# A change to a kernel

A Trainium2 kernel in raw Bass. Each change is traced through the code before it is run; then its result is given, and at the end why.

## The inputs

The reference program's inputs, by name, type and shape:

~~~text
x: float32 [4, 512, 512]
ctx_2048: float32 [4, 512, 512]
g_xattn: float32 [2]
g_ffn: float32 [2]
L0_xattn_w: float32 [512]
L0_xattn_u: float32 [512]
L0_ffn_w1: float32 [2048, 512]
L0_ffn_w2: float32 [2048, 512]
L0_ffn_w3: float32 [512, 2048]
L1_xattn_wq: float32 [512, 512]
L1_xattn_bq: float32 [512]
L1_xattn_wkv: float32 [1024, 512]
L1_xattn_bkv: float32 [1024]
L1_xattn_wp: float32 [512, 512]
L1_xattn_bp: float32 [512]
L1_ffn_gamma: float32 [512]
L1_ffn_W: float32 [512, 512]
~~~

## The kernel

This version passes the check below. Parts that the changes do not touch are left out, as marked.

~~~python
from contextlib import ExitStack
import concourse.bass as bass
from concourse import mybir
F32 = mybir.dt.float32
F16 = mybir.dt.float16
ALU = mybir.AluOpType
ACT = mybir.ActivationFunctionType
AX = mybir.AxisListType
P = 128
BATCH, SEQ, D = 4, 512, 512
TOK = BATCH * SEQ // P
TB = SEQ // P
DB = D // P
FF = 2048
FB = FF // P
# ... lines 16 to 18 left out
HEADS, DH = 16, 32
HG = P // DH
SCALE = DH ** -0.5
RND = 12582912.0
XUP = 1024.0
WUP = 256.0
LN_EPS = 1e-5
def up_to(eng, sem, value):
    if isinstance(value, int) and value <= 0:
        return
    eng.wait_ge(sem, value)
class Chain:
    def __init__(self, eng, sem):
        self.eng, self.sem, self.base, self.n = eng, sem, 0, 0
    def link(self, ins):
        ins.then_inc(self.sem, 1)
        self.n += 1
        self.eng.wait_ge(self.sem, self.base + self.n)
    def turn(self, per_turn, k):
        self.before, self.per_turn = self.base + self.n, per_turn
        self.base, self.n = self.before + per_turn * k, 0
    def turns_over(self, turns):
        assert self.n == self.per_turn, (self.n, self.per_turn)
        self.base, self.n = self.before + turns * self.per_turn, 0
def flamingo_kernel(nc, x, ctx_2048, g_xattn, g_ffn, w, u, w1, w2, w3, wq, bq, wkv, bkv, wp, bp, gamma, wl, out):
    stack = ExitStack()
    with stack:
# ... lines 46 to 58 left out
        X = sb("X", [P, TOK, D], F32)
        WQT = sb("WQT", [P, DB, D], F16)
        WPT = sb("WPT", [P, DB, D], F16)
        WLT = sb("WLT", [P, DB, D], F16)
        id32 = sb("id32", [P, P], F32)
        id16 = sb("id16", [P, P], F16)
# ... lines 65 to 70 left out
        W_, U_, BQ, BK = vec[:, 0:4], vec[:, 4:8], vec[:, 8:12], vec[:, 12:16]
        TG = vec[:, 16:20]
        NWP, UP = vec[:, 20:24], vec[:, 24:28]
        DEC, US, UM = vec[:, 28:32], vec[:, 32:36], vec[:, 36:40]
        ABSM, SWQP, RWQP = vec[:, 40:48], vec[:, 48:56], vec[:, 56:64]
# ... lines 76 to 79 left out
        absw = sb("absw", [P, 3, TOK], F32)
        st = sb("st", [P, TOK, 6], F32)
        mv = sb("mv", [P, TOK, 2], F32)
        rs = sb("rs", [P, TOK], F32)
# ... lines 84 to 87 left out
        A = sb("A", [P, 24576], F16)
        W1T = A[:, 0:8192].rearrange("p (k f) -> p k f", k=DB)
        W2T = A[:, 8192:16384].rearrange("p (k f) -> p k f", k=DB)
        W3T = A[:, 16384:24576].rearrange("p (k c) -> p k c", k=FB)
# ... lines 92 to 98 left out
        def part(count, dt, pat=None, **kw):
            n16 = count * (2 if dt == F32 else 1)
            a = B[:, used[0]:used[0] + n16]
            used[0] += n16
            assert used[0] <= NB, used[0]
            if dt == F32:
                a = a.bitcast(F32)
            return a.rearrange(pat, **kw) if pat else a
        WKVH = part(DB * 2 * D, F16, "p (k c) -> p k c", k=DB)
        WKVL = part(DB * 2 * D, F16, "p (k c) -> p k c", k=DB)
        CTX = part(TB * D, F32, "p (t d) -> p t d", t=TB)
        XN = part(TB * D, F32, "p (t d) -> p t d", t=TB)
        VT = part(DB * SEQ, F32, "p (k s) -> p k s", k=DB)
        CH = part(DB * SEQ, F16, "p (k s) -> p k s", k=DB)
        CL = part(DB * SEQ, F16, "p (k s) -> p k s", k=DB)
        wst = [part(3 * 512, F32, "p (w d) -> p w d", w=3) for _ in range(2)]
# ... lines 115 to 121 stand in the diff
        KHL = [part(2 * 512, F16, "p (h s) -> p h s", h=2) for _ in range(2)]
        VO = [part(512, F32) for _ in range(2)]
        ints = [XN[:, 0:2, :].rearrange("p t d -> p (t d)").bitcast(F16).rearrange("p (k d) -> p k d", k=DB),
                XN[:, 2:4, :].rearrange("p t d -> p (t d)").bitcast(F16).rearrange("p (k d) -> p k d", k=DB),
                CH]
        wl_raw = VT
        used[0] = 0
        PXN, PT, PD = part(512, F32), part(512, F32), part(512, F32)
        PHL = part(1024, F16, "p (h d) -> p h d", h=2)
        XQT = [part(1024, F16, "p (n t) -> p n t", t=P) for _ in range(2)]
# ... lines 132 to 141 left out
        PR = [A[:, 16384 + 1024 * n:16384 + 1024 * (n + 1)].bitcast(F32) for n in range(8)]
        QALL = part(2 * DB * TOK * P, F16, "p (h k s) -> p h k s", h=2, k=DB)
        LX, LI = part(D, F32), part(D, F16)
        LT = part(D, F16, "p (k t) -> p k t", k=DB)
        SXB, DIAG = part(P, F32), part(P, F32)
        QF, QB = part(D, F32, "p (k t) -> p k t", k=DB), part(D, F32, "p (k t) -> p k t", k=DB)
        QM, QSC, QR = part(4, F32), part(4, F32), part(4, F32)
        VB = part(TB * D, F32, "p (t d) -> p t d", t=TB)
        NMX = part(16, F32, "p (t j) -> p t j", t=TB)
        NHL = part(32, F16, "p (t h j) -> p t h j", t=TB, h=2)
        CT = part(512, F16)
        OT, SM = part(512, F32), part(512, F32)
        RDEN = part(16, F32)
        sc3 = part(64, F32, "p (n t) -> p n t", t=TB)
        FV, FR, ZM, ZAM, ZR, ZSC = (sc3[:, n, 0:2] for n in range(6))
        OM, OSC, OR, OST = (part(TOK, F32) for _ in range(4))
# ... lines 158 to 164 left out
        Z = part(2 * D, F32, "p (t d) -> p t d", t=2)
# ... lines 166 to 169 left out
        bank = [stack.enter_context(nc.psum_tensor(f"bank{n}", [P, 512], F32)) for n in range(8)]
        bank16 = [t[:, :].bitcast(F16) for t in bank]
        consts_set, small_in, wkv_in, wqp_in, wl_in = sem("consts_set"), sem("small_in"), sem("wkv_in"), sem("wqp_in"), sem("wl_in")
        x_in = [sem(f"x_in{b}") for b in range(BATCH)]
# ... lines 174 to 181 left out
        small_turned, small_out_act, small_out_dve = sem("small_turned"), sem("small_out_act"), sem("small_out_dve")
        vT_ps, ctx_hi, ctx_vt, ctx_lo = sem("vT_ps"), sem("ctx_hi"), sem("ctx_vt"), sem("ctx_lo")
        xn_ready, kT_ps, exp_k, exp_f, e_ready = sem("xn_ready"), sem("kT_ps"), sem("exp_k"), sem("exp_f"), sem("e_ready")
        ev_ready, ue_ready, uev_ready, scans_done = sem("ev_ready"), sem("ue_ready"), sem("uev_ready"), sem("scans_done")
        ratio_ready, y_ready, yT_ps, mixed = sem("ratio_ready"), sem("y_ready"), sem("yT_ps"), sem("mixed")
        signs, abs_done, wT_ps, wT_out = sem("signs"), sem("abs_done"), sem("wT_ps"), sem("wT_out")
        key_ps, key_f, key_hi, key_lo, val_ps, val_sb = sem("key_ps"), sem("key_f"), sem("key_hi"), sem("key_lo"), sem("val_ps"), sem("val_sb")
# ... lines 189 to 225 left out
        def batches(eng, turn_):
            turn_(0, True, False)
            with eng.Fori(1, BATCH - 1) as b:
                turn_(b, False, False)
            turn_(BATCH - 1, False, True)
        def there(u):
            return not isinstance(u, int) or u >= 0
        def following(b, g):
            return (b, g + 1) if g < DB - 1 else (b + 1, 0)
        def preceding(b, g):
            return (b, g - 1) if g else (b - 1, DB - 1)
# ... lines 237 to 240 left out
        def _(sp):
# ... lines 242 to 247 left out
            sp.dma_start(wkv_raw.rearrange("p (k d) -> p k d", d=D), tiled(wkv)).then_inc(wkv_in, 16)
            sp.dma_start(X[:, 0:TB, :], x_rows[:, 0:TB, :]).then_inc(x_in[0], 16)
            sp.dma_start(CTX, ctx_rows[0]).then_inc(ctx_in, 16)
# ... lines 251 to 253 left out
            for b in range(1, BATCH):
                sp.dma_start(X[:, TB * b:TB * b + TB, :], x_rows[:, TB * b:TB * b + TB, :]).then_inc(x_in[b], 16)
            def pieces(b, k):
# ... lines 257 to 260 left out
                else:
                    sp.wait_ge(signs, s - 1)
                    sp.wait_ge(abs_done, s - 1)
# ... lines 264 to 273 left out
            def mix(b, last):
                pieces(b, 0)
                pieces(b, 1)
                if not last:
                    sp.wait_ge(vT_ps, DB * b + DB)
                    sp.dma_start(CTX, ctx_rows[b + 1]).then_inc(ctx_in, 16)
                stores(b, 0)
                pieces(b, 2)
                stores(b, 1)
                pieces(b, 3)
                stores(b, 2)
                stores(b, 3)
# ... lines 286 to 319 left out
            def feed(b, first, last):
                for g in range(DB):
                    at_b, at_g = (b, DB - 1) if g == 0 else (b + 1, g - 1)
                    if not (first and g == 0 or last and g > 0):
                        load_kv(at_b, at_g, False)
                        load_q(at_b, at_g)
                    if not (last and g == DB - 1):
                        send_c(*following(b, g))
            batches(sp, feed)
            def store(s, live):
                if live(s - LAG):
                    u = s - LAG
                    sp.wait_ge(z_added, u + 1)
                    sp.dma_start(out_rows[:, bass.ds(u * 2, 2), :], X[:, bass.ds(u * 2, 2), :]).then_inc(out_done, 16)
# ... lines 334 to 336 left out
        def _(pool):
            step = Chain(pool, pool_step)
            for t in (id32, id16):
                step.link(nc.gpsimd.memset(t[:, :], 0.0))
                nc.gpsimd.affine_select(out=t[:, :], in_=t[:, :], compare_op=ALU.not_equal, fill=1.0, base=0,
                                        pattern=[[-1, P]], channel_multiplier=1).then_inc(consts_set, 1)
            nc.gpsimd.memset(ones[:, :], 1.0).then_inc(consts_set, 1)
            nc.gpsimd.memset(eps[:, 0:4], LN_EPS)
            nc.gpsimd.memset(eps[:, 4:8], 1e-6)
            nc.gpsimd.memset(held[:, :], 0.0)
            step.link(nc.gpsimd.memset(half[:, :], -0.5))
            nc.gpsimd.iota(IOTA, pattern=[[1, SEQ]], base=0, channel_multiplier=0,
                           allow_small_or_imprecise_dtypes=True).then_inc(consts_set, 1)
            for b in range(BATCH):
                cols = slice(TB * b, TB * b + TB)
                pool.wait_ge(stats_ready, b + 1)
# ... lines 353 to 378 stand in the diff
                        up_to(pool, k_out[k % 2], 16 * (2 * b + k // 2))
                    else:
                        pool.wait_ge(k_out[k % 2], (2 * b + k // 2) * 16)
                    nc.gpsimd.tensor_tensor(KHL[k % 2][:, 1, :], KF, KHL[k % 2][:, 0, :],
# ... lines 383 to 392 stand in the diff
                nc.gpsimd.tensor_tensor(rs1[:, 0:1], rs1[:, 0:1], half[:, 0:1], ALU.pow).then_inc(rstd2, 1)
            def prep_lo(i):
                pool.wait_ge(xhl, i + 1)
                pool.wait_ge(xhi, i + 1)
                up_to(pool, xT_ps, i)
                nc.gpsimd.tensor_tensor(PHL[:, 1, :], PD, PHL[:, 0, :], ALU.subtract).then_inc(xlo, 1)
            def lo_part(c, q):
                pool.wait_ge(d_done, c + 1)
                pool.wait_ge(hi_done, c + 1)
                up_to(pool, hT_ps, c - 1)
                nc.gpsimd.tensor_tensor(HLb[q][:, 1, :], Db[q], HLb[q][:, 0, :], ALU.subtract).then_inc(lo_done, 1)
            def q_rstd(u):
                pool.wait_ge(st3, u + 1)
                step.link(nc.gpsimd.tensor_tensor(rs1[:, 1:2], mv1[:, 1, 1:2], eps[:, 0:1], ALU.add))
                nc.gpsimd.tensor_tensor(rs1[:, 1:2], rs1[:, 1:2], half[:, 0:1], ALU.pow).then_inc(rstd3, 1)
            def q_diag(u):
                pool.wait_ge(qs3, u + 1)
                up_to(pool, sx_ps, u)
                nc.gpsimd.tensor_tensor(DIAG, id32[:, :], QSC[:, 0:1].to_broadcast([P, P]), ALU.mult).then_inc(diag3, 1)
            def q_low(u):
                pool.wait_ge(q_hi, u + 1)
                nc.gpsimd.tensor_tensor(held[:, 0:1], held[:, 1:2], held[:, 1:2], ALU.add)
                cols = bass.ds(u * P, P)
                nc.gpsimd.tensor_tensor(QALL[:, 1, :, cols], QB, QALL[:, 0, :, cols], ALU.subtract).then_inc(q_lo, 1)
# ... lines 417 to 451 left out
            with pool.Fori(0, TOK) as i:
                step.turn(1, i)
                rows = X[:, bass.ds(i, 1), :].rearrange("p a d -> p (a d)")
                step.link(nc.gpsimd.tensor_tensor(rows, rows, bp_all[:, :], ALU.add))
            step.turns_over(TOK)
            def out_step(s, live):
# ... lines 458 to 460 left out
                if live(s - 1):
                    u = s - 1
                    pool.wait_ge(ro_ready, u + 1)
                    on_both = lambda v: v[:, :].rearrange("p (a d) -> p a d", a=1).to_broadcast([P, 2, D])
                    nc.gpsimd.tensor_tensor(RO, RO, on_both(swp_all), ALU.mult).then_inc(ro_scaled, 1)
                    pool.wait_ge(ro_scaled, u + 1)
                    nc.gpsimd.tensor_tensor(held[:, 0:1], held[:, 1:2], held[:, 1:2], ALU.add)
                    rows = X[:, bass.ds(u * 2, 2), :]
                    nc.gpsimd.tensor_tensor(rows, rows, RO, ALU.add).then_inc(x3_ready, 1)
            pipeline(pool, out_step)
        @block.scalar
        def _(act):
            step = Chain(act, act_step)
            act.wait_ge(wkv_in, 16)
            nc.scalar.activation(wkv_hi, wkv_raw, ACT.Copy, scale=WUP).then_inc(wkv_hi_done, 1)
            act.wait_ge(vec_dve, 1)
            nc.scalar.activation(vec[:, 28:40], vec[:, 28:40], ACT.Exp).then_inc(vec_act, 1)
            nc.scalar.activation(TG, TG, ACT.Tanh).then_inc(vec_act, 1)
            act.wait_ge(wl_in, 16)
            nc.scalar.activation(T32[:, 2:6, :], wl_raw, ACT.Abs, accum_out=PART[:, 3:4]).then_inc(wl_sum, 1)
            for g in range(0, len(T_GROUPS), 2):
                act.wait_ge(small_turned, g + 1)
                nc.scalar.copy(turned_rows(g), bank_rows(g)).then_inc(small_out_act, 1)
            act.wait_ge(swp_ps, 1)
# ... lines 485 to 517 stand in the diff
                                         scale=1.0 / WUP).then_inc(key_f, 1)
                    act.wait_ge(key_f, s + 1)
                    if isinstance(b, int):
                        up_to(act, k_out[k % 2], 16 * (2 * b + k // 2))
# ... lines 522 to 540 stand in the diff
                up_to(act, xT_ps, i)
                nc.scalar.copy(PHL[:, 0, :], PD).then_inc(xhi, 1)
            def prep_out(i, q):
                act.wait_ge(xT_ps, i + 1)
                up_to(act, b_ps, FC * (i - 1))
                nc.scalar.copy(XQT[q].rearrange("p n t -> p (n t)"), bank16[7]).then_inc(xT_out, 1)
            def silu(c, q):
                act.wait_ge(a_ps, c + 1)
                up_to(act, h_done, c - 1)
                nc.scalar.activation(SAb[q], bank[q][:, :], ACT.Silu, scale=SA).then_inc(silu_done, 1)
# ... lines 551 to 553 left out
            def high(c, q):
                act.wait_ge(d_done, c + 1)
                up_to(act, hT_ps, c - 1)
                nc.scalar.copy(HLb[q][:, 0, :], Db[q]).then_inc(hi_done, 1)
            def turned_out(c, q):
                act.wait_ge(hT_ps, c + 1)
                up_to(act, down_ps, c - 3)
                nc.scalar.copy(HT[q].rearrange("p n t -> p (n t)"), bank16[4 + q % 2]).then_inc(hT_out, 1)
            def q_round(u):
                act.wait_ge(qs3, u + 1)
                nc.scalar.activation(LX, LX, ACT.Copy, bias=RND, scale=QR[:, 0:1]).then_inc(rnd3, 1)
            def q_operands(u):
# ... lines 566 to 568 left out
                nc.scalar.copy(LT.rearrange("p k t -> p (k t)"), bank16[7][:, 0:D])
                nc.scalar.copy(SXB, bank[7][:, D // 2:D // 2 + P]).then_inc(lt_out, 1)
            def q_bias(u):
                act.wait_ge(qf_ready, u + 1)
                up_to(act, q_lo, u)
                for k in range(DB):
                    last_ = nc.scalar.activation(QB[:, k, :], QF[:, k, :], ACT.Identity, bias=BQ[:, k:k + 1],
                                                 scale=SWQP[:, k:k + 1])
                last_.then_inc(qb_ready, 1)
                act.wait_ge(qb_ready, u + 1)
                nc.scalar.copy(QALL[:, 0, :, bass.ds(u * P, P)], QB).then_inc(q_hi, 1)
# ... lines 580 to 621 left out
            def c_out(b, g):
# ... lines 623 to 625 left out
                nc.scalar.copy(CT[0:8, :], bank16[4][0:8, 0:512]).then_inc(ct_ready, 1)
            def ot_out(b, g):
# ... lines 628 to 630 left out
                nc.scalar.copy(OT, bank[6][:, :]).then_inc(ot_ready, 1)
            def attend(b, first, last):
                for g in range(DB):
                    n = b * DB + g
                    for t in range(TB):
# ... lines 636 to 638 left out
                        for j in range(HG):
# ... lines 640 to 642 left out
                            nc.scalar.activation(PR[(HG * t + j) % 8], bank[2 + j % 2][:, :], ACT.Exp,
                                                 scale=SCALE).then_inc(exp_done, 1)
# ... lines 645 to 647 left out
            def out_step(s, live):
# ... lines 649 to 653 left out
                if live(s - 1):
                    act.wait_ge(w_ps, s)
                    up_to(act, x3_ready, s - 1)
                    for t in range(2):
                        last = nc.scalar.activation(RO[:, t, :], bank[t][:, :], ACT.Copy,
                                                    scale=OST[:, bass.ds((s - 1) * 2 + t, 1)])
                    last.then_inc(ro_ready, 1)
                if live(s - 3):
                    act.wait_ge(zi_ps, s - 2)
                    up_to(act, z_ps, s - 3)
                    nc.scalar.copy(ZT.rearrange("p n t -> p (n t)"), bank16[5]).then_inc(zt_out, 1)
                if live(s):
                    act.wait_ge(oi_ps, s + 1)
                    up_to(act, w_ps, s)
                    nc.scalar.copy(OIT.rearrange("p n t -> p (n t)"), bank16[4]).then_inc(oit_out, 1)
# ... lines 669 to 676 left out
        def _(pe):
            mm, turn = nc.tensor.matmul, nc.tensor.transpose
            pe.wait_ge(consts_set, 4)
            pe.wait_ge(small_in, 16 * NSMALL)
            turn(bank[6][:, 0:4 * DB], vrows[:, :], id32[0:4 * DB, 0:4 * DB]).then_inc(vec_ps, 1)
            for g, (src, _, n) in enumerate(T_GROUPS):
# ... lines 683 to 688 left out
                if g >= 4:
                    pe.wait_ge(small_out_act if g % 2 == 0 else small_out_dve, (g - 4) // 2 + 1)
                if g == 12:
                    pass
                rows = src.rearrange("p (t k d) -> p t k d", k=DB, d=P)
                for t in range(2):
                    for k in range(DB):
                        last = turn(bank16[g % 4][:, (DB * t + k) * P:(DB * t + k + 1) * P], rows[:, 2 * n + t, k, :],
                                    id16[:, :])
                last.then_inc(small_turned, 1)
                if g == 7:
                    pe.wait_ge(wl_sum, 1)
                    pe.wait_ge(vec_dve, 1)
                    mm(bank[6][:, 0:1], ones[:, :], PART[:, 3:4], start=True, stop=True).then_inc(wl_mean_ps, 1)
            pe.wait_ge(swp_diag, 1)
# ... lines 704 to 717 stand in the diff
                    pe.wait_ge(ctx_in, (b + 1) * 16)
                for k in range(DB):
                    s = b * DB + k
# ... lines 721 to 764 stand in the diff
            def x_turn(i):
                pe.wait_ge(xlo, i + 1)
                up_to(pe, xT_out, i)
                for h in range(2):
                    for k in range(DB):
                        last = turn(bank16[7][:, (DB * h + k) * P:(DB * h + k + 1) * P], PHL[:, h, k * P:k * P + P],
                                    id16[:, :])
                last.then_inc(xT_ps, 1)
            def up(i, j, a, c):
                if j == 0:
                    pe.wait_ge(xT_out, i + 1)
                q = j % 2
                for n, (wt, ready) in enumerate(((W1T, a_ps), (W2T, b_ps))):
# ... lines 778 to 781 left out
                    for m in range(2 * DB):
                        last = mm(bank[2 * n + q][:, :], XQT[a][:, m, :], wt[:, m % DB, j * 512:j * 512 + 512],
                                  start=(m == 0), stop=(m == 2 * DB - 1))
                    last.then_inc(ready, 1)
            def h_turn(c, q):
                pe.wait_ge(lo_done, c + 1)
                up_to(pe, hT_out, c - 1)
                for h in range(2):
                    for k in range(DB):
                        last = turn(bank16[4 + q][:, (DB * h + k) * P:(DB * h + k + 1) * P],
                                    HLb[q][:, h, k * P:k * P + P], id16[:, :])
# ... lines 793 to 801 left out
            def q_turn(u):
# ... lines 803 to 806 left out
                mm(bank[7][:, D // 2:D // 2 + P], ones[:, :], DIAG, start=True, stop=True).then_inc(sx_ps, 1)
            def q_project(u):
                pe.wait_ge(lt_out, u + 1)
                for k in range(DB):
                    for j in range(DB):
                        last_ = mm(bank[7][:, k * P:k * P + P], WQT[:, j, k * P:k * P + P], LT[:, j, :],
                                   start=(j == 0), stop=(j == DB - 1))
                last_.then_inc(qp_ps, 1)
# ... lines 815 to 853 left out
            def rows(b, g, n):
# ... lines 855 to 861 left out
            def c_turn(b, g):
# ... lines 863 to 865 left out
                for t in range(TB):
                    last_ = turn(bank16[4][0:8, t * P:t * P + P], NHL[:, t, :, :].rearrange("p h j -> p (h j)"), id16[:, :])
                last_.then_inc(c_ps, 1)
# ... lines 869 to 875 left out
            def weigh(b, g, t, what):
# ... lines 877 to 881 left out
                for j in range(HG):
                    lhs = VB[:, t, (HG * g + j) * DH:(HG * g + j + 1) * DH] if what == 0 else ones[:, 0:DH]
                    last_ = mm(bank[6 + what][DH * j:DH * j + DH, :], lhs, PR[(HG * t + j) % 8],
                               start=(t == 0), stop=(t == TB - 1))
                last_.then_inc((pv_half, pv_tile)[what], 1)
            def o_turn(b, g, final=False):
# ... lines 888 to 890 left out
                for t in range(TB):
                    last_ = turn(bank[5][:, t * P:t * P + P], OT[:, t * P:t * P + P], id32[:, :])
                last_.then_inc(o_ps, 1)
                pe.wait_ge(sm_ready, n + 1)
                pe.wait_ge(ct_ready, n + (1 if final else 2))
                for t in range(TB):
                    last_ = turn(bank[4][:, t * P:t * P + P], SM[:, t * P:t * P + P], id32[:, :])
                last_.then_inc(s_ps, 1)
# ... lines 899 to 936 left out
            pe.wait_ge(row_max, 16 * DB * BATCH)
            pe.wait_ge(exp_done, 16 * DB * BATCH)
            pe.wait_ge(den_ready, DB * BATCH)
            pe.wait_ge(o_norm, DB * BATCH)
            def turn_pair(to, src, done):
                for t in range(2):
                    for k in range(DB):
                        last_ = turn(to[:, (DB * t + k) * P:(DB * t + k + 1) * P], src[:, t, k * P:k * P + P], id16[:, :])
                last_.then_inc(done, 1)
            def project(first_bank, src, wt, done):
                for t in range(2):
                    for k in range(DB):
                        last_ = mm(bank[first_bank + t][:, :], src[:, DB * t + k, :], wt[:, k, :],
                                   start=(k == 0), stop=(k == DB - 1))
                last_.then_inc(done, 1)
# ... lines 952 to 971 left out
        def _(dve):
            step = Chain(dve, dve_step)
            link = step.link
            ts, tt, stt = nc.vector.tensor_scalar, nc.vector.tensor_tensor, nc.vector.scalar_tensor_tensor
            reduce, recip = nc.vector.tensor_reduce, nc.vector.reciprocal
# ... lines 977 to 983 left out
            ts(UM, UP, 0.0, None, ALU.min).then_inc(vec_dve, 1)
# ... lines 985 to 987 left out
            stt(wkv_lo, wkv_raw, WUP, wkv_hi, ALU.mult, ALU.subtract).then_inc(wkv_lo_done, 1)
# ... lines 989 to 996 left out
            def small_out(g):
                dve.wait_ge(small_turned, g + 1)
                nc.vector.tensor_copy(turned_rows(g), bank_rows(g)).then_inc(small_out_dve, 1)
# ... lines 1000 to 1005 left out
            link(recip(RWQP, SWQP))
            for n, raw in enumerate((wq_raw, wp_raw)):
                for k in range(DB):
                    last = ts(raw[:, k, :], raw[:, k, :], RWQP[:, 4 * n + k:4 * n + k + 1], RND, ALU.mult, ALU.add)
                link(last)
                ts(ints[n], raw, RND, 127.0, ALU.subtract, ALU.min).then_inc(ints_done, 1)
# ... lines 1012 to 1014 left out
            link(ts(LSC, bank[6][:, 0:1], 1.0 / (D * D), 1e-5, ALU.mult, ALU.add))
            link(recip(WS, LSC))
            dve.wait_ge(wl_sum, 1)
            link(ts(wl_raw, wl_raw, WS, RND, ALU.mult, ALU.add))
            link(ts(wl_raw, wl_raw, RND, -1.0, ALU.subtract, ALU.max))
            ts(ints[2], wl_raw, 1.0, None, ALU.min).then_inc(ints_done, 1)
            dve.wait_ge(consts_set, 4)
            diag = T32[:, 2, :].rearrange("p (k r) -> p k r", k=DB)
            for k in range(DB):
                last = ts(diag[:, k, :], id32[:, :], SWQP[:, 4 + k:5 + k], None, ALU.mult)
            last.then_inc(swp_diag, 1)
            for b in range(1, BATCH):
                dve.wait_ge(x_in[b], 16)
                for t in range(TB):
                    last = nc.vector.bn_stats(st[:, TB * b + t, :], X[:, TB * b + t, :])
                link(last)
                for t in range(TB):
                    last = nc.vector.bn_aggr(mv[:, TB * b + t, :], st[:, TB * b + t, :])
                last.then_inc(stats_ready, 1)
            small_out(9)
            small_out(11)
            small_out(13)
# ... lines 1037 to 1062 stand in the diff
                    nc.vector.tensor_tensor_scan(SUMW, DEC[:, k:k + 1].to_broadcast([P, SEQ]), E[k % 2], 0.0,
                                                 ALU.mult, ALU.add)
                    dve.wait_ge(ev_ready, s + 1)
# ... lines 1066 to 1091 stand in the diff
            link(ts(MEAN[:, 0:3], bank[7][:, 0:3], 1.0 / (FF * D), 1e-30, ALU.mult, ALU.max))
            link(tt(C3, MEAN[:, 0:1], MEAN[:, 1:2], ALU.mult))
            link(ts(TMPS, C3, 8.0, None, ALU.mult))
            link(recip(EPSH, TMPS))
            link(ts(EPSH, EPSH, LN_EPS / 127.0, None, ALU.mult))
            link(tt(C3, TMPS, MEAN[:, 2:3], ALU.mult))
            link(tt(C3, C3, TG[:, 2:3], ALU.mult))
            link(ts(TMPS, MEAN[:, 0:1], 8.0 * XUP, None, ALU.mult))
            link(recip(C2, TMPS))
            link(ts(SA, MEAN[:, 0:1], 1.0 / XUP, None, ALU.mult))
            dve.wait_ge(mixed, 4 * BATCH)
            dve.wait_ge(key_lo, 4 * BATCH)
# ... lines 1104 to 1106 left out
            dve.wait_ge(wT_out, 4 * BATCH)
            link(ts(TMPS, MEAN[:, 0:1], 1.0, None, ALU.mult))
            ts(TMPS, MEAN[:, 0:1], 1.0, None, ALU.mult).then_inc(ff_scales, 1)
            dve.wait_ge(ff_scales, 1)
            grouped = lambda a: a.rearrange("p (g e) -> p g e", g=NG)
            spread = lambda n: gsm[:, n, :].rearrange("p (g e) -> p g e", e=1).to_broadcast([P, NG, GS])
            def prep_stats(i):
                nc.vector.memset(held[:, 3:4], 0.0)
                link(nc.vector.bn_stats(st1[:, 0, :], X[:, bass.ds(i, 1), :].rearrange("p a d -> p (a d)")))
                nc.vector.memset(held[:, 2:3], 0.0)
                nc.vector.bn_aggr(mv1[:, 0, :], st1[:, 0, :]).then_inc(st2, 1)
            def prep_quant(i):
                dve.wait_ge(rstd2, i + 1)
                link(ts(PXN, X[:, bass.ds(i, 1), :].rearrange("p a d -> p (a d)"), mv1[:, 0, 0:1], rs1[:, 0:1],
                        ALU.subtract, ALU.mult))
                link(reduce(gsm[:, 4, :], grouped(PXN), AX.X, ALU.max, apply_absolute_value=True))
# ... lines 1123 to 1129 left out
            def hidden(c, q):
                dve.wait_ge(b_ps, c + 1)
                dve.wait_ge(silu_done, c + 1)
                stt(Hb[q], bank[2 + q][:, :], C2, SAb[q], ALU.mult, ALU.mult).then_inc(h_done, 1)
# ... lines 1134 to 1138 left out
            def scaled(c, q):
                dve.wait_ge(u_done, c + 1)
                up_to(dve, lo_done, c - 1)
                stt(grouped(Db[q]), grouped(Tb[q]), RND, spread(1), ALU.subtract, ALU.mult).then_inc(d_done, 1)
            def residual(i):
                if isinstance(i, int):
                    dve.wait_ge(down_ps, FC * (i + 1))
                else:
                    dve.wait_ge(down_ps, (i + 1) * FC)
                rows = X[:, bass.ds(i, 1), :].rearrange("p a d -> p (a d)")
                stt(rows, bank[6][:, :], C3, rows, ALU.mult, ALU.add).then_inc(down_read, 1)
# ... lines 1150 to 1154 left out
            def q_norm(u):
# ... lines 1156 to 1162 left out
                recip(QR[:, 0:1], QSC[:, 0:1]).then_inc(qs3, 1)
            def q_ints(u):
                dve.wait_ge(rnd3, u + 1)
                up_to(dve, sx_ps, u)
                ts(LI, LX, RND, 127.0, ALU.subtract, ALU.min).then_inc(li3, 1)
            def q_full(u):
                dve.wait_ge(qp_ps, u + 1)
                up_to(dve, q_hi, u)
                tt(QF, bank[7][:, :].rearrange("p (k t) -> p k t", k=DB),
                   SXB.rearrange("p (a t) -> p a t", a=1).to_broadcast([P, DB, P]), ALU.mult).then_inc(qf_ready, 1)
# ... lines 1173 to 1219 left out
            ts(LSC, LSC, TG[:, 3:4], None, ALU.mult).then_inc(area_free, 1)
# ... lines 1221 to 1225 left out
            def maxima(b, g, n):
# ... lines 1227 to 1229 left out
                reduce(NMX[:, t, j:j + 1], bank[n % 2][:, :], AX.X, ALU.max, negate=True).then_inc(row_max, 1)
            def max_parts(b, g):
# ... lines 1232 to 1234 left out
                tt(NHL[:, :, 1, :], NMX, NHL[:, :, 0, :], ALU.subtract).then_inc(c_parts, 1)
# ... lines 1236 to 1240 left out
            def normalize(b, g):
                n = b * DB + g
                dve.wait_ge(s_ps, n + 1)
                recip(RDEN, bank[4][:, 0:512:DH]).then_inc(den_ready, 1)
# ... lines 1245 to 1279 left out
            dve.wait_ge(o_norm, DB * BATCH)
# ... lines 1281 to 1283 left out
            ts(OST, OSC, TG[:, 1:2], None, ALU.mult).then_inc(osc_ready, 1)
            pair = lambda a, u: a[:, bass.ds(u * 2, 2), :]
            row = lambda u, t: flat(X[:, bass.ds(u * 2 + t, 1), :])
            def o_ints(u):
                dve.wait_ge(o_rounded, u + 1)
                up_to(dve, oi_ps, u)
                ts(OI, pair(OALL, u), RND, 127.0, ALU.subtract, ALU.min).then_inc(oi_ready, 1)
            def z_stats(u):
                dve.wait_ge(x3_ready, u + 1)
                nc.vector.memset(held[:, 3:4], 0.0)
                for t in range(2):
                    last_ = nc.vector.bn_stats(st1[:, t, :], row(u, t))
                link(last_)
                nc.vector.memset(held[:, 2:3], 0.0)
                for t in range(2):
                    last_ = nc.vector.bn_aggr(mv1[:, t, :], st1[:, t, :])
                link(last_)
                ts(FV, mv1[:, 0:2, 1], 1.0 + 1e-6, 1e-6 * LN_EPS, ALU.mult, ALU.add).then_inc(st4, 1)
            def z_scales(u):
                dve.wait_ge(f_ready, u + 1)
                up_to(dve, zi_ready, u)
                for t in range(2):
                    last_ = stt(Z[:, t, :], row(u, t), mv1[:, t, 0:1], gam_all[:, :], ALU.subtract, ALU.mult)
# ... lines 1307 to 1311 left out
                stt(ZR, ZR, 127.0, FR, ALU.mult, ALU.mult).then_inc(zs_ready, 1)
            def z_ints(u):
                dve.wait_ge(z_rounded, u + 1)
                up_to(dve, zi_ps, u)
                ts(ZI, Z, RND, 127.0, ALU.subtract, ALU.min).then_inc(zi_ready, 1)
            def z_add(u):
                dve.wait_ge(z_ps, u + 1)
                for t in range(2):
                    last_ = stt(row(u, t), bank[2 + t][:, :], ZSC[:, t:t + 1], row(u, t), ALU.mult, ALU.add)
                last_.then_inc(z_added, 1)
# ... lines 1322 to 1361 left out
~~~

## The check

Each version is built for the chip and then run in the instruction-level simulator with its race detector on. The run must end, and the outputs must be finite and agree with the reference within bounds. A version can fail by a data race, a semaphore race, a deadlock, NaN or inf, wrong values, a read of memory that it has not written, or a refusal by the build. The simulator fills memory that was never written with NaN and refuses most reads of bytes that still belong to an earlier tile.

## Change 1, to the kernel above

~~~diff
--- before.py
+++ after.py
@@ -115,7 +115,8 @@
         wsg = part(3 * 512, F16, "p (w d) -> p w d", w=3)
         T32 = part(10 * 512, F32, "p (n s) -> p n s", n=10)
         E = [T32[:, 0, :], T32[:, 1, :]]
-        ER, FT, EV, SUMW, SUMV, IOTA, UE, UEV = (T32[:, n, :] for n in range(2, 10))
+        ER, FT, EV, SUMW, SUMV, IOTA, UE0, UEV = (T32[:, n, :] for n in range(2, 10))
+        UE = [UE0, part(512, F32)]
         YT = part(512, F32)
         JUNK = part(512, F32)
         KF = part(512, F32)
@@ -353,26 +354,35 @@
                 step.link(nc.gpsimd.tensor_scalar(rs[:, cols], mv[:, cols, 1], 1.0, LN_EPS, ALU.mult, ALU.add))
                 nc.gpsimd.tensor_tensor(rs[:, cols], rs[:, cols], half[:, cols], ALU.pow).then_inc(rstd_ready, 1)
             pool.wait_ge(vec_act, 2)
-            def mix(b):
+            def low_context(b, k):
+                s = b * DB + k
+                pool.wait_ge(ctx_hi, s + 1)
+                pool.wait_ge(ctx_vt, s + 1)
+                if k == 0:
+                    up_to(pool, val_ps, DB * b)
+                nc.gpsimd.tensor_tensor(CL[:, k, :], VT[:, k, :], CH[:, k, :], ALU.subtract).then_inc(ctx_lo, 1)
+            def weights(b, k):
+                s = b * DB + k
+                pool.wait_ge(exp_k, s + 1)
+                pool.wait_ge(exp_f, s + 1)
+                up_to(pool, scans_done, s - 1)
+                up_to(pool, ue_ready, s)
+                nc.gpsimd.tensor_tensor(E[k % 2], ER, FT, ALU.mult).then_inc(e_ready, 1)
+                pool.wait_ge(e_ready, s + 1)
+                up_to(pool, y_ready, s - 1)
+                nc.gpsimd.tensor_tensor(UE[k % 2], E[k % 2], UM[:, k:k + 1].to_broadcast([P, SEQ]),
+                                        ALU.mult).then_inc(ue_ready, 1)
+            def mix(b, first, last):
                 for k in range(DB):
                     s = b * DB + k
-                    pool.wait_ge(ctx_hi, s + 1)
-                    pool.wait_ge(ctx_vt, s + 1)
+                    pool.wait_ge(ev_ready, s + 1)
+                    up_to(pool, y_ready, s)
+                    nc.gpsimd.tensor_tensor(UEV, EV, UM[:, k:k + 1].to_broadcast([P, SEQ]), ALU.mult).then_inc(uev_ready, 1)
                     if k == 0:
-                        up_to(pool, val_ps, DB * b)
-                    nc.gpsimd.tensor_tensor(CL[:, k, :], VT[:, k, :], CH[:, k, :], ALU.subtract).then_inc(ctx_lo, 1)
-                for k in range(DB):
-                    s = b * DB + k
-                    pool.wait_ge(exp_k, s + 1)
-                    pool.wait_ge(exp_f, s + 1)
-                    up_to(pool, scans_done, s - 1)
-                    up_to(pool, ue_ready, s)
-                    nc.gpsimd.tensor_tensor(E[k % 2], ER, FT, ALU.mult).then_inc(e_ready, 1)
-                    pool.wait_ge(e_ready, s + 1)
-                    up_to(pool, y_ready, s)
-                    nc.gpsimd.tensor_tensor(UE, E[k % 2], UM[:, k:k + 1].to_broadcast([P, SEQ]), ALU.mult).then_inc(ue_ready, 1)
-                    pool.wait_ge(ev_ready, s + 1)
-                    nc.gpsimd.tensor_tensor(UEV, EV, UM[:, k:k + 1].to_broadcast([P, SEQ]), ALU.mult).then_inc(uev_ready, 1)
+                        low_context(b, 2)
+                        low_context(b, 3)
+                    if not (last and k == DB - 1):
+                        weights(*following(b, k))
                     pool.wait_ge(key_f, s + 1)
                     pool.wait_ge(key_hi, s + 1)
                     if isinstance(b, int):
@@ -383,10 +393,14 @@
                                             ALU.subtract).then_inc(key_lo, 1)
                     pool.wait_ge(ratio_ready, s + 1)
                     up_to(pool, yT_ps, s)
-                    nc.gpsimd.tensor_tensor(YT, UEV, UE, ALU.mult).then_inc(y_ready, 1)
-            mix(0)
-            with pool.Fori(1, BATCH) as b:
-                mix(b)
+                    nc.gpsimd.tensor_tensor(YT, UEV, UE[k % 2], ALU.mult).then_inc(y_ready, 1)
+                    if k == DB - 1 and not last:
+                        low_context(b + 1, 0)
+                        low_context(b + 1, 1)
+            low_context(0, 0)
+            low_context(0, 1)
+            weights(0, 0)
+            batches(pool, mix)
             def prep(i):
                 pool.wait_ge(st2, i + 1)
                 step.link(nc.gpsimd.tensor_tensor(rs1[:, 0:1], mv1[:, 0, 1:2], eps[:, 0:1], ALU.add))
@@ -485,33 +499,39 @@
             nc.scalar.copy(swp_all[:, :], bank[7][:, :]).then_inc(small_out_act, 1)
             act.wait_ge(vec_act, 2)
             act.wait_ge(consts_set, 4)
-            def mix(b):
+            def high_context(b):
                 for k in range(DB):
-                    s = b * DB + k
-                    act.wait_ge(vT_ps, s + 1)
+                    act.wait_ge(vT_ps, b * DB + k + 1)
                     if k == 0:
                         up_to(act, val_ps, DB * b)
                     nc.scalar.copy(CH[:, k, :], bank[1 + k % 2][:, :]).then_inc(ctx_hi, 1)
+            def exponentials(b, k):
+                s = b * DB + k
+                act.wait_ge(kT_ps, s + 1)
+                up_to(act, e_ready, s)
+                nc.scalar.activation(ER, bank[0][:, :], ACT.Exp).then_inc(exp_k, 1)
+                nc.scalar.activation(FT, IOTA, ACT.Exp, scale=NWP[:, k:k + 1]).then_inc(exp_f, 1)
+            def weights_out(b, k):
+                s = b * DB + k
+                act.wait_ge(wT_ps, s + 1)
+                rows = bass.ds(s * P, P)
+                nc.scalar.copy(W1T[:, :, rows], bank16[4][:, 0:512].rearrange("p (k r) -> p k r", k=DB))
+                nc.scalar.copy(W2T[:, :, rows], bank16[4][:, 512:1024].rearrange("p (k r) -> p k r", k=DB))
+                nc.scalar.copy(W3T[:, DB * k:DB * k + DB, bass.ds(b * P, P)],
+                               bank16[5][:, 0:512].rearrange("p (k r) -> p k r", k=DB)).then_inc(wT_out, 1)
+            def mix(b, first, last):
                 for k in range(DB):
                     s = b * DB + k
-                    act.wait_ge(kT_ps, s + 1)
-                    up_to(act, e_ready, s)
-                    nc.scalar.activation(ER, bank[0][:, :], ACT.Exp).then_inc(exp_k, 1)
-                    nc.scalar.activation(FT, IOTA, ACT.Exp, scale=NWP[:, k:k + 1]).then_inc(exp_f, 1)
+                    if not (last and k == DB - 1):
+                        exponentials(*following(b, k))
                     if isinstance(b, int):
                         up_to(act, piece_in[k % 2], 48 * (2 * b + k // 2 + 1))
                     else:
                         act.wait_ge(piece_in[k % 2], (2 * b + k // 2 + 1) * 48)
                     up_to(act, wT_ps, s)
                     nc.scalar.activation(wsg, wst[k % 2], ACT.Sign).then_inc(signs, 1)
-                    up_to(act, abs_done, s)
-                    for n in range(3):
-                        ins = nc.scalar.activation(JUNK, wst[k % 2][:, n, :], ACT.Abs,
-                                                   accum_out=absw[:, n, bass.ds(s, 1)])
-                        if n < 2:
-                            step.link(ins)
-                        else:
-                            ins.then_inc(abs_done, 1)
+                    if not (first and k == 0):
+                        weights_out(*preceding(b, k))
                     act.wait_ge(key_ps, s + 1)
                     up_to(act, key_lo, s)
                     nc.scalar.activation(KF, bank[6][:, :], ACT.Identity, bias=BK[:, k:k + 1],
@@ -522,19 +542,26 @@
                     else:
                         act.wait_ge(k_out[k % 2], (2 * b + k // 2) * 16)
                     nc.scalar.copy(KHL[k % 2][:, 0, :], KF).then_inc(key_hi, 1)
-                    act.wait_ge(wT_ps, s + 1)
-                    if k == 0:
-                        up_to(act, small_out_dve, 7)
-                    rows = bass.ds(s * P, P)
-                    nc.scalar.copy(W1T[:, :, rows], bank16[4][:, 0:512].rearrange("p (k r) -> p k r", k=DB))
-                    nc.scalar.copy(W2T[:, :, rows], bank16[4][:, 512:1024].rearrange("p (k r) -> p k r", k=DB))
-                    nc.scalar.copy(W3T[:, DB * k:DB * k + DB, bass.ds(b * P, P)],
-                                   bank16[5][:, 0:512].rearrange("p (k r) -> p k r", k=DB)).then_inc(wT_out, 1)
-            mix(0)
-            with act.Fori(1, BATCH) as b:
+                    if k == DB - 1 and not last:
+                        high_context(b + 1)
+                    up_to(act, abs_done, s)
+                    for n in range(3):
+                        ins = nc.scalar.activation(JUNK, wst[k % 2][:, n, :], ACT.Abs,
+                                                   accum_out=absw[:, n, bass.ds(s, 1)])
+                        if n < 2:
+                            step.link(ins)
+                        else:
+                            ins.then_inc(abs_done, 1)
+            act.wait_ge(small_out_dve, 7)
+            high_context(0)
+            exponentials(0, 0)
+            mix(0, True, False)
+            with act.Fori(1, BATCH - 1) as b:
                 step.turn(2 * DB, b - 1)
-                mix(b)
-            step.turns_over(BATCH - 1)
+                mix(b, False, False)
+            step.turns_over(BATCH - 2)
+            mix(BATCH - 1, False, True)
+            weights_out(BATCH - 1, DB - 1)
             act.wait_ge(ff_scales, 1)
             def prep_hi(i):
                 act.wait_ge(xhl, i + 1)
@@ -704,14 +731,15 @@
             mm(bank[7][:, :], ones[:, :], T32[:, 2, :], start=True, stop=True).then_inc(swp_ps, 1)
             pe.wait_ge(small_out_act, 8)
             pe.wait_ge(small_out_dve, 7)
-            def mix(b):
-                def key_turn(k):
-                    s = b * DB + k
+            def key_turn(b, k):
+                s = b * DB + k
+                if k == 0:
                     pe.wait_ge(xn_ready, b + 1)
-                    up_to(pe, exp_k, s)
-                    for t in range(TB):
-                        last = turn(bank[0][:, t * P:t * P + P], XN[:, t, k * P:k * P + P], id32[:, :])
-                    last.then_inc(kT_ps, 1)
+                up_to(pe, exp_k, s)
+                for t in range(TB):
+                    last_ = turn(bank[0][:, t * P:t * P + P], XN[:, t, k * P:k * P + P], id32[:, :])
+                last_.then_inc(kT_ps, 1)
+            def context_turn(b):
                 if isinstance(b, int):
                     pe.wait_ge(ctx_in, 16 * (b + 1))
                 else:
@@ -721,44 +749,53 @@
                     up_to(pe, ctx_hi, s - 1)
                     up_to(pe, ctx_vt, s - 1)
                     for t in range(TB):
-                        last = turn(bank[1 + k % 2][:, t * P:t * P + P], CTX[:, t, k * P:k * P + P], id32[:, :])
-                    last.then_inc(vT_ps, 1)
-                key_turn(0)
+                        last_ = turn(bank[1 + k % 2][:, t * P:t * P + P], CTX[:, t, k * P:k * P + P], id32[:, :])
+                    last_.then_inc(vT_ps, 1)
+            def y_turn(s):
+                pe.wait_ge(y_ready, s + 1)
+                up_to(pe, mixed, s)
+                for t in range(TB):
+                    last_ = turn(bank[3][:, t * P:t * P + P], YT[:, t * P:t * P + P], id32[:, :])
+                last_.then_inc(yT_ps, 1)
+            parts = [(p, j) for p in range(3) for j in range(DB)]
+            operands = ((WKVH, CH), (WKVL, CH), (WKVH, CL))
+            def mix(b, first, last):
                 for k in range(DB):
                     s = b * DB + k
-                    if k < DB - 1:
-                        key_turn(k + 1)
+                    if not (last and k == DB - 1):
+                        key_turn(*following(b, k))
+                    if k == 0:
+                        pe.wait_ge(ctx_hi, DB * b + DB)
+                    up_to(pe, key_f, s)
+                    for p, j in parts:
+                        if k == 0 and p == 2 and j == 0:
+                            pe.wait_ge(ctx_lo, DB * b + DB)
+                        wt, cx = operands[p]
+                        last_ = mm(bank[6][:, :], wt[:, j, k * P:k * P + P], cx[:, j, :],
+                                   start=(p == 0 and j == 0), stop=(p == 2 and j == DB - 1))
+                    last_.then_inc(key_ps, 1)
+                    up_to(pe, val_sb, s)
+                    for p, j in parts:
+                        wt, cx = operands[p]
+                        last_ = mm(bank[7][:, :], cx[:, j, k * P:k * P + P], wt[:, j, D:2 * D],
+                                   start=(p == 0 and j == 0), stop=(p == 2 and j == DB - 1))
+                    last_.then_inc(val_ps, 1)
+                    if not (first and k == 0):
+                        y_turn(s - 1)
+                    if k == DB - 1 and not last:
+                        context_turn(b + 1)
                     pe.wait_ge(signs, s + 1)
                     up_to(pe, wT_out, s)
                     for n in range(3):
                         for j in range(DB):
                             q = DB * n + j
-                            last = turn(bank16[4 + q // 8][:, q % 8 * P:q % 8 * P + P], wsg[:, n, j * P:j * P + P],
-                                        id16[:, :])
-                    last.then_inc(wT_ps, 1)
-                    pe.wait_ge(ctx_hi, DB * b + DB)
-                    pe.wait_ge(ctx_lo, DB * b + DB)
-                    up_to(pe, key_f, s)
-                    pairs = [(p, j) for p in range(3) for j in range(DB)]
-                    for p, j in pairs:
-                        wt, cx = ((WKVH, CH), (WKVH, CL), (WKVL, CH))[p]
-                        last = mm(bank[6][:, :], wt[:, j, k * P:k * P + P], cx[:, j, :],
-                                  start=(p == 0 and j == 0), stop=(p == 2 and j == DB - 1))
-                    last.then_inc(key_ps, 1)
-                    up_to(pe, val_sb, s)
-                    for p, j in pairs:
-                        wt, cx = ((WKVH, CH), (WKVH, CL), (WKVL, CH))[p]
-                        last = mm(bank[7][:, :], cx[:, j, k * P:k * P + P], wt[:, j, D:2 * D],
-                                  start=(p == 0 and j == 0), stop=(p == 2 and j == DB - 1))
-                    last.then_inc(val_ps, 1)
-                    pe.wait_ge(y_ready, s + 1)
-                    up_to(pe, mixed, s)
-                    for t in range(TB):
-                        last = turn(bank[3][:, t * P:t * P + P], YT[:, t * P:t * P + P], id32[:, :])
-                    last.then_inc(yT_ps, 1)
-            mix(0)
-            with pe.Fori(1, BATCH) as b:
-                mix(b)
+                            last_ = turn(bank16[4 + q // 8][:, q % 8 * P:q % 8 * P + P], wsg[:, n, j * P:j * P + P],
+                                         id16[:, :])
+                    last_.then_inc(wT_ps, 1)
+            context_turn(0)
+            key_turn(0, 0)
+            batches(pe, mix)
+            y_turn(DB * BATCH - 1)
             pe.wait_ge(means_in, 1)
             mm(bank[7][:, 0:3], ones[:, :], PART[:, 0:3], start=True, stop=True).then_inc(means_ps, 1)
             pe.wait_ge(ff_scales, 1)
@@ -1037,26 +1074,29 @@
             dve.wait_ge(small_out_act, 8)
             dve.wait_ge(vec_act, 2)
             dve.wait_ge(rstd_ready, BATCH)
-            def mix(b):
+            def normed(b):
                 up_to(dve, kT_ps, DB * b)
                 for t in range(TB):
                     i = b * TB + t
-                    last = ts(XN[:, t, :], X[:, bass.ds(i, 1), :].rearrange("p a d -> p (a d)"), mv[:, bass.ds(i, 1), 0],
-                              rs[:, bass.ds(i, 1)], ALU.subtract, ALU.mult)
-                last.then_inc(xn_ready, 1)
+                    last_ = ts(XN[:, t, :], X[:, bass.ds(i, 1), :].rearrange("p a d -> p (a d)"), mv[:, bass.ds(i, 1), 0],
+                               rs[:, bass.ds(i, 1)], ALU.subtract, ALU.mult)
+                last_.then_inc(xn_ready, 1)
+            def context(b):
                 for k in range(DB):
                     s = b * DB + k
                     dve.wait_ge(vT_ps, s + 1)
                     dve.wait_ge(ctx_hi, s + 1)
                     nc.vector.tensor_copy(VT[:, k, :], bank[1 + k % 2][:, :]).then_inc(ctx_vt, 1)
-                dve.wait_ge(ctx_vt, DB * b + DB)
-                def residual(s, k):
-                    dve.wait_ge(yT_ps, s + 1)
-                    rows = X[:, bass.ds(b * TB, TB), k * P:k * P + P]
-                    stt(rows, bank[3][:, :].rearrange("p (t c) -> p t c", t=TB), TG[:, 0:1], rows,
-                        ALU.mult, ALU.add).then_inc(mixed, 1)
+            def residual(b, k):
+                dve.wait_ge(yT_ps, b * DB + k + 1)
+                rows = X[:, bass.ds(b * TB, TB), k * P:k * P + P]
+                stt(rows, bank[3][:, :].rearrange("p (t c) -> p t c", t=TB), TG[:, 0:1], rows,
+                    ALU.mult, ALU.add).then_inc(mixed, 1)
+            def mix(b, first, last):
                 for k in range(DB):
                     s = b * DB + k
+                    if k == 0:
+                        dve.wait_ge(ctx_vt, DB * b + DB)
                     dve.wait_ge(e_ready, s + 1)
                     up_to(dve, uev_ready, s)
                     tt(EV, E[k % 2], VT[:, k, :], ALU.mult).then_inc(ev_ready, 1)
@@ -1066,26 +1106,34 @@
                     nc.vector.tensor_tensor_scan(SUMV, DEC[:, k:k + 1].to_broadcast([P, SEQ]), EV, 0.0,
                                                  ALU.mult, ALU.add).then_inc(scans_done, 1)
                     dve.wait_ge(scans_done, s + 1)
+                    dve.wait_ge(ue_ready, s + 1)
+                    stt(UE[k % 2][:, 1:SEQ], SUMW[:, 0:SEQ - 1], US[:, k:k + 1], UE[k % 2][:, 1:SEQ], ALU.mult, ALU.add)
                     dve.wait_ge(uev_ready, s + 1)
-                    stt(UE[:, 1:SEQ], SUMW[:, 0:SEQ - 1], US[:, k:k + 1], UE[:, 1:SEQ], ALU.mult, ALU.add)
                     stt(UEV[:, 1:SEQ], SUMV[:, 0:SEQ - 1], US[:, k:k + 1], UEV[:, 1:SEQ], ALU.mult, ALU.add)
-                    nc.vector.memset(UE[:, 0:1], 1.0)
+                    nc.vector.memset(UE[k % 2][:, 0:1], 1.0)
                     link(nc.vector.tensor_copy(UEV[:, 0:1], VT[:, k, 0:1]))
-                    recip(UE, UE).then_inc(ratio_ready, 1)
-                    if k > 0:
-                        residual(s - 1, k - 1)
+                    recip(UE[k % 2], UE[k % 2]).then_inc(ratio_ready, 1)
+                    if k == 2 and not last:
+                        normed(b + 1)
+                    if not (first and k == 0):
+                        residual(*preceding(b, k))
                     dve.wait_ge(val_ps, s + 1)
                     if isinstance(b, int):
                         up_to(dve, v_out[k % 2], 16 * (2 * b + k // 2))
                     else:
                         dve.wait_ge(v_out[k % 2], (2 * b + k // 2) * 16)
                     stt(VO[k % 2], bank[7][:, :], 1.0 / WUP, bv_all[:, :], ALU.mult, ALU.add).then_inc(val_sb, 1)
-                residual(b * DB + DB - 1, DB - 1)
-            mix(0)
-            with dve.Fori(1, BATCH) as b:
+                    if k == DB - 1 and not last:
+                        context(b + 1)
+            normed(0)
+            context(0)
+            mix(0, True, False)
+            with dve.Fori(1, BATCH - 1) as b:
                 step.turn(DB, b - 1)
-                mix(b)
-            step.turns_over(BATCH - 1)
+                mix(b, False, False)
+            step.turns_over(BATCH - 2)
+            mix(BATCH - 1, False, True)
+            residual(BATCH - 1, DB - 1)
             dve.wait_ge(abs_done, DB * BATCH)
             reduce(PART[:, 0:3], absw[:, :, :], AX.X, ALU.add).then_inc(means_in, 1)
             dve.wait_ge(means_ps, 1)
~~~

### Trace

Step 1, the hunks in order.
- Allocation: `UE` becomes `[UE0, part(512, F32)]`; YT, JUNK, KF, KHL and VO shift up by 1024 F16 elements.
- Pool: the old `mix` splits into `low_context`, `weights` and `mix`; E, UE, UEV, CL; weights run one step ahead, under `batches`.
- ACT: `high_context`, `exponentials`, `weights_out`; abs moves after key_hi; turns become 2; the `small_out_dve` wait moves to the front.
- PE: `key_turn`, `context_turn`, `y_turn`; banks 0-7; the low-part operands are reordered; y turned one step late.
- DVE: `normed`, `context`, `residual`; `normed(b + 1)` at k == 2, `context(b + 1)` at k == 3.

Step 2, space. Summed in F16 elements: WKVH, WKVL, CTX, XN, VT 20480; CH, CL 4096; wst 6144; wsg 1536; T32 10240; UE[1], YT, JUNK, KF 4096; KHL 2048; VO 2048. The total is 50688, up from 49664, a growth of 2 KiB. `assert used[0] <= NB` guards it, but NB stands in left-out lines, so this cannot be closed either way. `used[0] = 0` restarts the next layout, and nothing printed addresses B by a fixed offset there.

Step 3, is each UE half free when written? `weights` for step s waits `y_ready` to s-1, so YT of s-2, the last reader of UE[s%2], is done. Step 2: y_ready 1, YT(0). Step 5: y_ready 4, YT(3). E[s%2] waits `scans_done` s-1, so both scans and the EV product of s-2 are over; the Pool's own read is covered by `ue_ready` s. UE[1] is first written whole by weights(0,1), and DVE now waits `dve.wait_ge(ue_ready, s + 1)` before its stt. That wait is needed because the old cover came only from uev_ready, and it is present.

Step 4, UEV and EV. Pool writes UEV after `ev_ready` s+1 and `up_to(pool, y_ready, s)`, so YT(s-1) has finished reading. DVE overwrites EV after `up_to(dve, uev_ready, s)`. ER and FT are rewritten after `up_to(act, e_ready, s)`. YT is overwritten after `yT_ps` s. All ordered by completion semaphores. On DVE, recip reads UE after the linked UEV copy, whose wait follows the earlier stt and memset; the skill page on the Vector engine warns that a same-engine read-after-write needs a semaphore, and that link supplies it.

Step 5, can CH, CL or VT be overwritten too early? `high_context(b+1)` waits `val_ps` 4(b+1) at k == 0: for b=0 this is 4, after all key and value products of batch 0. Those products passed `pe.wait_ge(ctx_lo, DB * b + DB)`, so Pool's reads of CH and VT also finished. `context(b+1)` writes VT after `ctx_hi` s+1, which lies behind that val_ps. DVE's own VT reads at k=3 come before it, and the linked copy is the last. `low_context(b+1,0)` has the same val_ps wait. PE reads CL only after ctx_lo; the order hi·hi, lo·hi, hi·lo pairs the same operands as before, and start and stop still sit on the first and twelfth matmul.

Step 6, PSUM. Bank 0: key_turn(s) waits exp_k s, so the exponential of s-1 has read it. Banks 1 and 2: for s, ctx_hi and ctx_vt reach s-1, covering the s-2 tenant; ACT reads first and DVE waits `ctx_hi`, so the two engines never share the bank at one time, which the skill page on PSUM calls an error. Bank 3: y_turn(s) waits mixed s. Banks 4 and 5: `wT_out` s. Bank 6: key_f s. Bank 7: val_sb s; later the means matmul follows means_in, which DVE issues after all its VO reads and with a wait on abs_done. Closed.

Step 7, the start, for deadlock. PE context_turn(0) needs ctx_in and, from k=2, ctx_hi 1 and ctx_vt 1. ACT high_context(0) and DVE context(0) serve these; DVE ran normed(0) first, without a blocker. PE then does key_turn(0,0); ACT exponentials(0,0); Pool low_context 0 and 1, weights(0,0). DVE EV(0) meets e_ready 1; Pool UEV(0), then low_context 2 and 3 give ctx_lo 4, for which PE waits in its third operand pass. PE had already issued key_turn(0,1) on exp_k 1, so weights(0,1) gets its exponentials. No cycle.

Step 8, a batch boundary, b=1, k=3, s=7. PE key_turn(2,0) wants xn_ready 3. DVE normed(2) ran at k == 2, waiting kT_ps 8; key_turn(1,3) was issued at PE's k=2 start, so this comes. ACT exponentials(2,0), sign, weights_out(6) on wT_ps 7, key_f on key_ps 8, key_hi, then high_context(2). PE after its products does y_turn(6) on y_ready 7, then context_turn(2), where k=2 wants ctx_vt 9. DVE reaches context(2) after UEV(7), residual(6) on yT_ps 7 and VO(7) on val_ps 8, all earlier on PE. Pool UEV(7) precedes weights(2,0), so DVE is not held. ctx_in 48 was requested in SP's mix(1) after vT_ps 8, already met. Signs(7) lies before high_context on ACT, so PE's weight turn follows.

Step 9, does moving abs behind high_context starve SP? pieces(2,1), s=9, wait signs 8 and abs_done 8. Abs(7) comes after high_context(2), whose CTX load was issued in SP's previous batch, before stores(1,0). So SP does not hold what ACT needs. pieces(2,0) needs only abs_done 7. Store lines are partly left out; their visible companions key_lo(7) and val_sb(7) do not depend on abs(7).

Step 10, wst, wsg and JUNK. The sign for s waits wT_ps s, the previous turn of wsg. Abs and sign both precede SP's reload through signs and abs_done s-1. JUNK is ordered by abs_done s and two links.

Step 11, loop counts. ACT links 8 per batch: batch 0 static, `step.turn(2 * DB, b - 1)` for b=1 and 2, `turns_over(BATCH - 2)` adds 16, batch 3 adds 8. DVE has 4 links per batch with the same form. `assert self.n == self.per_turn` holds. preceding(b,0) gives b-1, so weights_out writes rows (4b-1)*128 and W3T column block b-1; following(b,3) gives (b+1,0). Guards omit both ends: first skips s=-1, last skips s=16.

Step 12, the tail. PE y_turn(15) after batches; DVE residual(3,3) brings mixed to 16; ACT weights_out(3,3) meets wT_ps 16 and brings wT_out to 16, before its wait on ff_scales. DVE requires wT_out 16 before ff_scales, so no circle. Batch totals of every counter remain 16.

Step 13, removed waits. ACT's `small_out_dve` 7 at k == 0 is replaced by the unconditional `act.wait_ge(small_out_dve, 7)`, whose producers do not need later ACT work. xn_ready is waited only at k == 0, which covers the batch. ctx_vt for EV is kept at k == 0. Every counter has one incrementing engine, so no mixed increments meet a wait. XN overwrite by normed(b+1) is behind kT_ps 4(b+1).

Step 14, weighing. No fault is found in the printed lines; the one open item is NB. The riskiest new access is the early refill of CH and VT for the next batch, closed by `up_to(act, val_ps, DB * b)` together with PE's ctx_lo wait. The forecast is that the version passes.

Verdict before the run: it passes the check (chance of passing: 85 in 100).

### Result

The version passed the check.

## Why change 1 passed

A near version deadlocked:

~~~text
DeadlockException: Deadlock detected!
simulate(): machine quiescent with 23 timeline(s) still parked — deadlock:
  core 0 I-107: parked on SemWait { wait: SyncWait { sync_type: semaphore, id: 156, ant_name: Some("val_sb"), wait_mode: sem_ge_imm, wait_value: Some(4), wait_reg: None }, receive_overhead_ns: 0 }
  core 0 I-1697: parked on SemWait { wait: SyncWait { sync_type: semaphore, id: 130, ant_name: Some("vT_ps"), wait_mode: sem_ge_imm, wait_value: Some(7), wait_reg: None }, receive_overhead_ns: 8 }
[cut]
~~~

From that version to this one:

~~~diff
--- before.py
+++ after.py
@@ -781,4 +781,6 @@
                                    start=(p == 0 and j == 0), stop=(p == 2 and j == DB - 1))
                     last_.then_inc(val_ps, 1)
+                    if not (first and k == 0):
+                        y_turn(s - 1)
                     if k == DB - 1 and not last:
                         context_turn(b + 1)
@@ -791,6 +793,4 @@
                                          id16[:, :])
                     last_.then_inc(wT_ps, 1)
-                    if not (first and k == 0):
-                        y_turn(s - 1)
             context_turn(0)
             key_turn(0, 0)
~~~

The easiest place to break is PE at k == DB - 1, where `context_turn(b + 1)` sits beside the delayed `y_turn(s - 1)`. For b=0, s=3, the third trip of `context_turn(1)` (s=6) waits `ctx_hi` 5 and `ctx_vt` 5. `ctx_vt` 5 comes from DVE's `context(1)`, which DVE reaches only after `residual(0, 2)` (waiting `yT_ps` 3) and the `VO` write that brings `val_sb` to 4. `yT_ps` 3 comes from `y_turn(2)`. The passing version issues `y_turn(s - 1)` before `context_turn(b + 1)`, so DVE gets through.

The near version issued `y_turn(s - 1)` last, after the weight turns. PE then stands at `ctx_vt` 5 before it can issue `y_turn(2)`, and DVE stands at `yT_ps` 3 before it can give `ctx_vt` 5. The message fits: I-1697 on `vT_ps` 7 is likely ACT's `high_context(1)` at k=2, and I-107 on `val_sb` 4 likely an SP store of V. Both are victims; the PE and DVE waits are in the cut part.

The rule comes from the code: each engine's instructions stand behind its earlier waits, so two engines whose next waits need each other's later work stop for ever. The simulator pass settles nothing about the chip.

The trace in hindsight. The forecast was right. Step 8 decided it: for b=1 it puts `y_turn(6)` before `context_turn(2)`, whose k=2 trip wants `ctx_vt` 9, and notes that DVE reaches `context(2)` only after `residual` on `yT_ps` 7. That is the order that the near version broke. Step 14 named another access, the refill of CH and VT, as riskiest.

Step 12 is false in "Batch totals of every counter remain 16": `xn_ready` is incremented once per `normed`, 4 in all.

Step 2 left NB open and step 9 rested partly on left-out SP lines; the pass settles that the build accepts the space and that SP does not stall this run.

To carry over. When software pipelining moves next-batch work ahead on several in-order engines, check at each batch boundary that an engine's delayed step, here PE's `y_turn(s - 1)`, is issued before that same engine waits for something that another engine gives only after that step.
